# A change to a kernel

A Trainium2 kernel in raw Bass. Each change is traced through the code before it is run; then its result is given, and at the end why.

## The inputs

The reference program's inputs, by name, type and shape:

~~~text
x: float32 [6250, 128]
src: int32 [200000]
dst: int32 [200000]
edge_attr_64: float32 [200000, 64]
edge_type_8: int32 [200000]
edge_weight: float32 [200000]
L0_gnn_W: float32 [128, 128]
L0_gnn_b: float32 [128]
L1_gnn_node_proj_w: float32 [128, 128]
L1_gnn_node_proj_b: float32 [128]
L1_gnn_edge_W: float32 [2, 8, 128, 128]
L1_gnn_edge_b: float32 [2, 8, 128]
L1_gnn_gru_wih: float32 [2, 384, 128]
L1_gnn_gru_whh: float32 [2, 384, 128]
L1_gnn_gru_bih: float32 [2, 384]
L1_gnn_gru_bhh: float32 [2, 384]
L1_gnn_out_w: float32 [128, 128]
L1_gnn_out_b: float32 [128]
L2_gnn_W: float32 [8, 128, 16]
L2_gnn_a: float32 [8, 32, 1]
L2_gnn_ln_gamma: float32 [128]
L2_gnn_ln_beta: float32 [128]
L3_gnn_global_state: float32 [64]
L3_gnn_Wm1: float32 [128, 256]
L3_gnn_bm1: float32 [128]
L3_gnn_Wm2: float32 [128, 128]
L3_gnn_bm2: float32 [128]
L3_gnn_Wu1: float32 [128, 320]
L3_gnn_bu1: float32 [128]
L3_gnn_Wu2: float32 [128, 128]
L3_gnn_bu2: float32 [128]
L3_gnn_ln_g: float32 [128]
L3_gnn_ln_b: float32 [128]
~~~

## The kernel

This version passes the check below. Parts that the changes do not touch are left out, as marked.

~~~python
from contextlib import ExitStack
import concourse.bass as bass
from concourse import mybir
F32 = mybir.dt.float32
BF16 = mybir.dt.bfloat16
I32 = mybir.dt.int32
U8 = mybir.dt.uint8
U32 = mybir.dt.uint32
ALU = mybir.AluOpType
ACT = mybir.ActivationFunctionType
AX = mybir.AxisListType.X
ds = bass.ds
P = 128
D = 128
N = 6250
E = 200000
NT = -(-N // P)
NPAD = NT * P
NLAST = N - (NT - 1) * P
TC = 7
NCH = NT // TC
CW = TC * P
# ... lines 23 to 30 stand in the diff
H = 8
HD = 16
ED = 64
ACCW = NPAD + P
FAR = 1000000
# ... lines 36 to 44 left out
NB = NT * P
BK = 2 * NT
# ... lines 47 to 56 stand in the diff
    def step(self, ins):
        ins.then_inc(self.sem, 1)
        self.n += 1
        self.eng.wait_ge(self.sem, self.base + self.n)
def passed(eng, tick):
    eng.sem_inc(tick, 1)
def over(ap, n):
# ... lines 64 to 74 stand in the diff
    items_d = dram("items_d", [KCAP, 4], I32)
    src_d = dram("src_d", [P, NG * GC], I32)
    row_d = dram("row_d", [P, NG * GC], I32)
    gcn_d = dram("gcn_d", [NPAD, D])
# ... lines 79 to 85 left out
    wgt_d = dram("wgt_d", [P, NG * GC])
# ... lines 87 to 90 left out
    def sb(ctx, name, shape, dt=F32):
        return ctx.enter_context(nc.sbuf_tensor(name, shape, dt))
    def ps(ctx, name, shape):
        return ctx.enter_context(nc.psum_tensor(name, shape, F32))
    in_stage = []
    def sems(prefix, names):
        made = [nc.alloc_semaphore(name=f"{prefix}_{n}") for n in names.split()]
        in_stage.extend(made)
        return made
# ... lines 100 to 103 left out
    with ExitStack() as whole:
        tick = whole.enter_context(nc.semaphore("tick"))
        X = sb(whole, "X", [P, NPAD])
        HB = sb(whole, "HB", [P, NPAD])
        acc = sb(whole, "acc", [P, ACCW])
        dstI = sb(whole, "dstI", [P, NG * GC], I32)
# ... lines 110 to 112 left out
        ident = sb(whole, "ident", [P, P])
        ones = sb(whole, "ones", [P, P])
        wt_late = sb(whole, "wt_late", [P, (NW - W_HEADS) * P])
        w0 = sb(whole, "w0", [P, D])
        wall = sb(whole, "wall", [P, D])
        wa = sb(whole, "wa", [P, 2 * H])
        wcomb = sb(whole, "wcomb", [P, D])
        bias = sb(whole, "bias", [P, 11, D])
        bcol = sb(whole, "bcol", [P, 32])
# ... lines 122 to 132 left out
        S = sb(whole, "S", [P, NT, 2 * H])
# ... lines 134 to 138 left out
        C_PROJ, C_IH, C_HH, C_RZ = 0, 1, 7, 13
        nsum = sb(whole, "nsum", [P, 1])
        early = whole.enter_context(ExitStack())
        wt_early = sb(early, "wt_early", [P, W_HEADS * P])
        parts = early.enter_context(ExitStack())
        FLD = sb(parts, "FLD", [P, NG, 5, GC], BF16)
        KEY0 = sb(parts, "KEY0", [P, NG * GC])
        first = parts.enter_context(ExitStack())
        wgt = sb(first, "wgt", [P, NG * GC])
        def W(i, n=1):
# ... lines 149 to 308 stand in the diff
                    own.step(V.tensor_tensor(out=bias[:, B_U1, :], in0=bias[:, B_U1, :], in1=sps[:, 256:384], op=ALU.add))
                    own.step(V.tensor_copy(bias[:, B_V, :], sps[:, 384:512]))
                    dve.sem_inc(minis, 1)
                    dve.wait_ge(mini, 2)
                    own.step(V.tensor_copy(wcomb[:], sps[:, 0:128]))
        def turn_tiles(pe, out_ps, in_sb):
            for t in range(TC):
                mm = pe.transpose(out_ps[:, t * P:(t + 1) * P], in_sb[:, t * P:(t + 1) * P], ident[:])
            return mm
        def times(pe, out_ps, tiles_sb, w, width=D):
            for t in range(TC):
                mm = pe.matmul(out_ps[:, t * width:(t + 1) * width], tiles_sb[:, t * P:(t + 1) * P], w, start=True, stop=True)
            return mm
        def norm(dve, own, r, sq, st, var_ready, rooted, turn, n, k):
# ... lines 323 to 328 left out
            V.tensor_scalar(st[:, TC:2 * TC], st[:, TC:2 * TC], 1.0 / D, EPS, ALU.mult, ALU.add).then_inc(var_ready, 1)
# ... lines 330 to 333 left out
        def root(act, st, var_ready, rooted, turn, n, k):
            act.wait_ge(var_ready, turn * n + (k + 1))
            act.activation(st[:, TC:2 * TC], st[:, TC:2 * TC], ACT.Sqrt).then_inc(rooted, 1)
        def tiles3(ap):
            return ap.rearrange("p (t f) -> p t f", f=D)
        with ExitStack() as ctx:
# ... lines 340 to 354 left out
            last = acc[:, 4 * CW + NG * GC:][:, 3 * P:4 * P]
            tt = sb(ctx, "tt", [P, 3])
            ttI = sb(ctx, "ttI", [P, 1], I32)
            tps = ps(ctx, "tps", [P, 2, P])
            cps = ps(ctx, "cps", [P, 8])
            lps = ps(ctx, "lps", [P, P])
# ... lines 361 to 372 stand in the diff
                    pool.iota(kk[:], [[1, KCAP]], base=0, channel_multiplier=0,
                              allow_small_or_imprecise_dtypes=True).then_inc(iotas, 1)
                    pool.iota(kcol[:], [[P, KT]], base=0, channel_multiplier=1,
                              allow_small_or_imprecise_dtypes=True).then_inc(iotas, 1)
                    pool.iota(kf[:], [[SL, KCAP // SL + 1]], base=0, channel_multiplier=0,
                              allow_small_or_imprecise_dtypes=True).then_inc(iotas, 1)
                    own = Chain(pool, split)
                    wg3, wr3 = (w.rearrange("p (g c) -> p g c", c=GC) for w in (wgt[:], wr))
                    own.step(nc.gpsimd.tensor_copy(FLD[:, :, 2, :], wg3))
                    own.step(nc.gpsimd.tensor_tensor(out=wr3, in0=wg3, in1=FLD[:, :, 2, :], op=ALU.subtract))
                    own.step(nc.gpsimd.tensor_copy(FLD[:, :, 3, :], wr3))
                    own.step(nc.gpsimd.tensor_tensor(out=wr3, in0=wr3, in1=FLD[:, :, 3, :], op=ALU.subtract))
# ... lines 385 to 399 stand in the diff
                    own.step(V.tensor_copy(dstF[:], dstI[:]))
                    own.step(V.tensor_copy(identb[:], ident[:]))
                    own.step(V.tensor_copy(onesb[:], ones[:]))
                    own.step(V.tensor_tensor(out=trib[:], in0=iota_row[:], in1=iota_col[:].to_broadcast([P, P]), op=ALU.is_gt))
# ... lines 404 to 411 left out
                    dve.wait_ge(turned, 1)
# ... lines 413 to 426 left out
                    dve.wait_ge(iotas, 3)
                    own.step(V.tensor_scalar(sel[0:NG], kk[0:NG], gm[0:NG, 3:4], None, ALU.is_lt))
                    V.scalar_tensor_tensor(out=sel[0:NG], in0=kk[0:NG], scalar=gm[0:NG, 4:5], in1=sel[0:NG],
                                           op0=ALU.is_ge, op1=ALU.mult).then_inc(sels, 1)
# ... lines 431 to 440 left out
                    dve.sem_inc(table, 1)
# ... lines 442 to 461 left out
                @block.tensor
# ... lines 463 to 476 stand in the diff
                    pe.transpose(tps[:, 1, :], mm_[:, 1, :], ident[:]).then_inc(turned, 1)
# ... lines 478 to 486 left out
                    pe.transpose(lps[:], last, ident[:]).then_inc(lastt, 1)
                    pe.wait_ge(tcol, 1)
                    pe.transpose(lps[0:1, 0:NCH], tt[0:NCH, 1:2], ident[0:NCH, 0:NCH])
                    pe.transpose(lps[0:1, NCH:2 * NCH], tt[0:NCH, 2:3], ident[0:NCH, 0:NCH]).then_inc(trow, 1)
                    x_times_w(4, NCH)
                @block.sync
                def _(sp):
                    sp.wait_ge(table, 1)
                    sp.dma_start(items_d.rearrange("(k p) c -> p k c", p=P), itI[:]).then_inc(stored, 16)
                    sp.wait_ge(stored, 16)
        first.close()
        RECS = X[:, 0:5 * NTP * NT // 2].bitcast(BF16).rearrange("p (f b) -> p f b", f=5)
        with ExitStack() as ctx:
            ctx.callback(end_stage)
            itm = sb(ctx, "prep_itm", [P, SL, 4], I32)
# ... lines 502 to 546 left out
            with nc.Block() as block:
# ... lines 548 to 778 left out
                def _(pe):
# ... lines 780 to 830 left out
                    for q in range(NTQ):
                        if q >= 2:
                            pe.wait_ge(copied, q - 1)
# ... lines 834 to 840 left out
                    pe.matmul(over_all, nsum[:], ones[:, 0:1], start=True, stop=True).then_inc(totalled, 1)
# ... lines 842 to 848 left out
        def aggregate(name, table, index, stage, rest=None, attr=False, sl=SL):
            to = turns_o if rest else turns_to[:, (sl // SL - 1) * (NCH + 1):(sl // SL) * (NCH + 1)]
            weighted, factored = rest == "weights", rest == "factors"
            with ExitStack() as ctx:
                ctx.callback(end_stage)
                G = sb(ctx, f"{name}_G", [P, sl, GC, D])
# ... lines 855 to 857 left out
                itm = sb(ctx, f"{name}_itm", [P, sl, 4], I32)
                hs = sl // 2
                PS = ps(ctx, f"{name}_PS", [P, 8, 512])
# ... lines 861 to 864 left out
                gathered = sems(name, " ".join(f"gathered{s}" for s in range(sl)))
                items_in = sems(name, "items_in0 items_in1")
                idx_in, picked, added, product, oh_ready, chain, rows_ready, acc_ready, done = sems(
                    name, "idx_in picked added product oh_ready chain rows_ready acc_ready done")
                if rest:
                    dst2 = sb(ctx, f"{name}_dst2", [P, NG * GC], I32)
                    dsts_in, = sems(name, "dsts_in")
                if weighted:
                    wgt = sb(ctx, f"{name}_wgt", [P, NG * GC])
                if factored:
                    exs = sb(ctx, f"{name}_exs", [P, sl, GC * H])
# ... lines 876 to 893 stand in the diff
                    def _(sp):
# ... lines 895 to 897 left out
                        if weighted:
                            sp.dma_start(wgt[:], wgt_d).then_inc(dsts_in, 16)
                        n = sp.value_load(to[0:1, NCH:NCH + 1], min_val=1, max_val=KCAP // sl)
                        with sp.Fori(0, n) as i:
                            for s in range(sl):
# ... lines 903 to 912 left out
                                if attr:
                                    if s % hs == 0:
# ... lines 915 to 943 stand in the diff
                                turns(act, to, c, items)
                            run.scalar(act, c)
                    @block.gpsimd
                    def _(pool):
                        pool.wait_ge(idx_in, 16)
                        n = pool.value_load(to[0:1, NCH:NCH + 1], min_val=1, max_val=KCAP // sl)
                        with pool.Fori(0, n) as i:
# ... lines 951 to 957 left out
                            for s in range(sl):
# ... lines 959 to 962 left out
                                for c in range(GC):
                                    pool.indirect_dma_start(
                                        G[:, s, c, :], None, table,
                                        bass.IndirectOffsetOnAxis(ap=rid[:, s, c:c + 1].bitcast(U32), axis=0)
                                    ).then_inc(gathered[s], 16)
                                if s + 1 < sl and not (s + 1) % hs:
                                    pick(s + 1)
# ... lines 970 to 977 stand in the diff
                            first = 1
                            dve.wait_ge(chain, first)
                        else:
                            dve.wait_ge(dsts_in, 32 if weighted else 16)
                        def items(i):
# ... lines 983 to 997 left out
                            def own_part(s):
                                if factored:
                                    dve.wait_ge(gathered[s], i * 16 * GC + 16 * GC)
                                    dve.wait_ge(ex_in[s], i * 32 + 32)
                                    V.tensor_tensor(out=G[:, s].rearrange("p c (h j) -> p (c h) j", h=H),
                                                    in0=G[:, s].rearrange("p c (h j) -> p (c h) j", h=H),
                                                    in1=over(exs[:, s], HD),
                                                    op=ALU.mult).then_inc(rows_ready, 1)
# ... lines 1006 to 1015 stand in the diff
                                k = i * sl + s
# ... lines 1017 to 1019 left out
                                col = dve.value_load(itm[0:1, s, 1:2], min_val=0, max_val=N - 1)
                                dve.wait_ge(product, k + 1)
# ... lines 1022 to 1029 left out
                            run.vector(dve, c)
                            dve.wait_ge(done, c + 1)
# ... lines 1032 to 1061 stand in the diff
                                    pe.wait_ge(rows_ready, k + 1)
                                pe.wait_ge(added, k + sl - 1)
                                for c in range(GC):
                                    mm = pe.matmul(wp[s % 2], G[:, s, c, :], OH[:, s % 2, c, :], start=c == 0, stop=c == GC - 1)
                                mm.then_inc(product, 1)
# ... lines 1067 to 1071 left out
        def block_pass(name, recd=None):
            gcn = name == "gcn"
            with ExitStack() as ctx:
# ... lines 1075 to 1089 left out
                U = len(HU)
                W2 = 2 * U
                first_of = [sum(HU[:u]) for u in range(U)]
                rows_in = sems(name, "rows_in0 rows_in1")
                ex_in = sems(name, "ex_in0 ex_in1")
                chain, scaled, stored, part, rest, hotT, hotD, got, weighed, added, taken, back = sems(
                    name, "chain scaled stored part rest hotT hotD got weighed added taken back")
                with nc.Block() as block:
                    @block.sync
                    def _(sp):
                        if gcn:
                            sp.wait_ge(rest, 2 * NCH)
                        else:
                            for c in range(NCH):
                                sp.wait_ge(scaled, c + 1)
                                sp.dma_start(heads_d[c * CW:(c + 1) * CW].rearrange("(t p) f -> p t f", p=P),
                                             tiles3(HB[:, c * CW:(c + 1) * CW])).then_inc(stored, 16)
# ... lines 1107 to 1116 left out
                            sp.wait_ge((rows_in if gcn else ex_in)[ip], 16 * (NTP // 2))
                        if gcn:
# ... lines 1119 to 1127 stand in the diff
                        dve.sem_inc(weighed, W2)
# ... lines 1129 to 1196 left out
                    def _(act):
                        act.sem_inc(taken, 1)
                        for a in range(3):
                            for c in range(NCH):
                                at = slice(c * CW, (c + 1) * CW)
                                if a:
                                    act.wait_ge(rest, (a - 1) * NCH + c + 1)
                                elif not gcn:
                                    act.wait_ge(scaled, c + 1)
                                act.copy(H3[:, a, at], (acc if a else HB)[:, at]).then_inc(part, 1)
                        with act.Fori(0, NTP) as i:
                            act.wait_ge(added, i * U + U + 2)
                            act.copy(acc[:, ds(i * P, P)], accp).then_inc(taken, 1)
# ... lines 1210 to 1248 left out
        def banks(PS, b, n=CW):
            return PS[:, b:b + 2].rearrange("p a n -> p (a n)")[:, 0:n]
        HW_ = CW // 2
# ... lines 1252 to 1571 left out
                def _(pool):
                    pool.iota(real[:], [[P, NT]], base=0, channel_multiplier=1,
                              allow_small_or_imprecise_dtypes=True).then_inc(iotas, 1)
# ... lines 1575 to 1605 left out
                def _(pe):
                    pe.wait_ge(maxed, 1)
                    pe.transpose(mp[0:2 * H, :], mx[:], ident[:]).then_inc(turned, 1)
                    pe.wait_ge(diag, 1)
                    pe.matmul(bp[:], ones[0:2 * H, :], dg[:], start=True, stop=True).then_inc(spread, 1)
                @block.sync
                def _(sp):
                    for f, rec in enumerate((recS, recD[:])):
                        sp.dma_start(rec, rec_d[:, f, :]).then_inc(recs_in, 16)
                    sp.wait_ge(tables, 1)
                    sp.dma_start(att_d.rearrange("(t p) s -> p t s", p=P), A[:]).then_inc(stored, 16)
                    sp.dma_start(sj_d[0:NPAD].rearrange("(t p) s -> p t s", p=P),
                                 J3[:, 0:NT].rearrange("p t a s -> p t (a s)")).then_inc(stored, 16)
                    sp.dma_start(sj_d[NPAD:ACCW], zr[:]).then_inc(stored, 16)
                    sp.wait_ge(stored, 48)
                    sp.wait_ge(recs_in, 32)
# ... lines 1622 to 1630 left out
        def block_attention(name):
            with ExitStack() as ctx:
                ctx.callback(end_stage)
                U, NI = len(AU), NTP // 2
# ... lines 1635 to 1648 left out
                XP = ps(ctx, f"{name}_XP", [P, 6, 512])
# ... lines 1650 to 1659 left out
                    def _(sp):
                        with sp.Fori(0, NI) as n:
                            for ip in range(2):
                                sp.wait_ge(hotT, n * W2 + (ip + 1) * U)
                                sp.dma_start(rowsb[:, ip].rearrange("p f n -> p (f n)"),
                                             slot_d[ds(n * 2 + ip, 1)].rearrange("i f j r -> i (f j r)").to_broadcast([P, 2 * NB])
                                             ).then_inc(rows_in[ip], 16)
                        for ip in range(2):
                            sp.wait_ge(rows_in[ip], 16 * NI)
# ... lines 1669 to 1888 left out
                    def _(pool):
                        n = pool.value_load(turns_o[0:1, NCH:NCH + 1], min_val=1, max_val=KCAP // sl)
                        with pool.Fori(0, n) as i:
                            for s in range(sl):
                                pool.wait_ge(idx_ready[s], i * 16 + 16)
                                passed(pool, tick)
                                for c in range(GC):
                                    pool.indirect_dma_start(
                                        G[:, s, c, :], None, att_d,
                                        bass.IndirectOffsetOnAxis(ap=idx[:, s, c:c + 1].bitcast(U32), axis=0)
                                    ).then_inc(gathered[s], 16)
# ... lines 1900 to 1991 left out
        _, (n_rounds,) = nc.values_load_multi_w_load_instructions(rounds[:], min_val=0, max_val=ROUNDS,
                                                                   bass_reorder=False)
        with nc.If(n_rounds > 0):
# ... lines 1995 to 2000 left out
                    def _(dve):
                        own = Chain(dve, ends)
                        own.step(V.tensor_copy(b_now, rows(sj_ends[:, 0:H], NT)))
                        own.step(V.tensor_copy(b_hi, rows(sj_ends[:, 0:H], NT)))
                        own.step(V.tensor_scalar(b_lo, rows(sj_ends[:, H:2 * H], NT), -1.0, None, ALU.mult))
            with nc.Fori(0, ROUNDS):
                with ExitStack() as ctx:
                    ctx.callback(end_stage)
                    chain, drawn, stored = sems("draw", "chain drawn stored")
                    with nc.Block() as block:
# ... lines 2011 to 2032 left out
                        def _(sp):
                            sp.wait_ge(drawn, 1)
                            sp.dma_start(att_d.rearrange("(t p) s -> p t s", p=P), A[:]).then_inc(stored, 16)
                            sp.wait_ge(stored, 16)
# ... lines 2037 to 2039 left out
        block_pass("heads", recd=recD[:])
# ... lines 2041 to 2059 stand in the diff
    build(nc, *args)
    r = _run(nc, [arrays], core_ids=[0])
    return r.results[0]["out_0"]
~~~

## The check

Each version is built for the chip and then run in the instruction-level simulator with its race detector on. The run must end, and the outputs must be finite and agree with the reference within bounds. A version can fail by a data race, a semaphore race, a deadlock, NaN or inf, wrong values, a read of memory that it has not written, or a refusal by the build. The simulator fills memory that was never written with NaN and refuses most reads of bytes that still belong to an earlier tile. The race detector takes semaphore waits and drains, with what follows from them, as order. Queue order serves between TensorE's matmuls and transposes, except in the row-tile case below; on another engine it does not order a compute instruction's write after an earlier compute instruction's read, whatever the distance. It also counts as data races, when nothing orders them, two engines on one PSUM bank and 32-partition quadrant, reads included; two matmuls from different row tiles of one tiling mode into one bank and quadrant; and two Pool instructions in which different Q7 cores both read or both write the same 16 partitions, the cores being counted from each operand's start partition. A wait on an engine's compute instruction covers its earlier compute instructions. Most reads of SBUF or PSUM bytes last written under another tensor's name are refused, padding included.

## Change 1, to the kernel above

~~~diff
--- before.py
+++ after.py
@@ -23,8 +23,6 @@
 GC = 14
 GE = GC * P
 NG = -(-E // GE)
-PLAST = (E - (NG - 1) * GE) // GC
-CLAST = (E - (NG - 1) * GE) % GC
 SL = 4
 FS = 2
 T = 8
@@ -47,10 +45,11 @@
 MISS = 100000.0
 AU = [17, 16, 16]
 HU = [12, 12, 12, 13]
-assert NT == NCH * TC and NG <= P and CLAST > 0
+assert NT == NCH * TC and NG <= P and GC % 2 == 0
 W_PROJ, W_EDGE, W_IH, W_HH, W_OUT, W_HEADS, W_M1X, W_M1E, W_M1G, W_U1X, W_U1A, W_U1G, W_U2 = (
-    0, 1, 17, 23, 29, 30, 31, 32, 33, 34, 35, 36, 37)
-NW = 40
+    0, 1, 17, 23, 29, 30, 31, 32, 34, 35, 36, 37, 38)
+NW = 39
+NCOL = 50
 class Chain:
     def __init__(self, eng, sem, per_turn=0, turn=0):
         self.eng, self.sem, self.n, self.base = eng, sem, 0, turn * per_turn
@@ -64,11 +63,7 @@
     return ap.unsqueeze(2).to_broadcast([ap.shape[0], ap.shape[1], n])
 def rows(ap, n):
     return ap.unsqueeze(1).to_broadcast([ap.shape[0], n, ap.shape[1]])
-def build(nc, x, src, dst, edge_attr_64, edge_type_8, edge_weight, L0_gnn_W, L0_gnn_b, L1_gnn_node_proj_w,
-          L1_gnn_node_proj_b, L1_gnn_edge_W, L1_gnn_edge_b, L1_gnn_gru_wih, L1_gnn_gru_whh, L1_gnn_gru_bih,
-          L1_gnn_gru_bhh, L1_gnn_out_w, L1_gnn_out_b, L2_gnn_W, L2_gnn_a, L2_gnn_ln_gamma, L2_gnn_ln_beta,
-          L3_gnn_global_state, L3_gnn_Wm1, L3_gnn_bm1, L3_gnn_Wm2, L3_gnn_bm2, L3_gnn_Wu1, L3_gnn_bu1,
-          L3_gnn_Wu2, L3_gnn_bu2, L3_gnn_ln_g, L3_gnn_ln_b, out):
+def build(nc, x, xT, src, dst, edge_type, edge_weight, edge_attr, wpack, mats, rowpack, colpack, out):
     V = nc.vector
     def dram(name, shape, dt=F32):
         return nc.dram_tensor(name, shape, dt, kind="Internal").ap()
@@ -149,160 +144,81 @@
             return wt_early[:, i * P:(i + n) * P] if i < W_HEADS else wt_late[:, (i - W_HEADS) * P:(i - W_HEADS + n) * P]
         with ExitStack() as ctx:
             ctx.callback(end_stage)
-            ws = sb(ctx, "ws", [P, NW * P])
             wm2 = sb(ctx, "wm2", [P, D])
             srcI = sb(ctx, "srcI", [P, NG * GC], I32)
             typI = sb(ctx, "typI", [P, NG * GC], I32)
             rowI = sb(ctx, "rowI", [P, NG * GC], I32)
             tmpI = sb(ctx, "tmpI", [P, NG * GC], I32)
-            acol = sb(ctx, "acol", [P, 2])
-            a_blk = sb(ctx, "a_blk", [P, 2 * H])
-            hmask = sb(ctx, "hmask", [P, H])
-            h8 = sb(ctx, "h8", [P, H])
-            gcol = sb(ctx, "gcol", [ED, 1])
-            bm2c = sb(ctx, "bm2c", [P, 1])
+            cols = sb(ctx, "cols", [P, NCOL])
             vecs = sb(ctx, "vecs", [P, 2, P])
-            wps = ps(ctx, "wps", [P, 2, 512])
             sps = ps(ctx, "sps", [P, 512])
-            fill, x_in, edges_in, w_in, small_in, iotas, wtp, wtc, mini, minis, made, chain, rowed = sems(
-                "setup", "fill x_in edges_in w_in small_in iotas wtp wtc mini minis made chain rowed")
+            x_in, src_in, dst_in, typ_in, wgt_in, w_in, small_in, iotas, mini, minis, made, chain, rowed, stored = sems(
+                "setup", "x_in src_in dst_in typ_in wgt_in w_in small_in iotas mini minis made chain rowed stored")
             with nc.Block() as block:
-                w_loads = []
-                def wload(slot, ap, n=1, view=None):
-                    w_loads.append((slot, ap, n))
-                wload(W_PROJ, L1_gnn_node_proj_w)
-                for l in range(2):
-                    w_loads.append((W_EDGE + 8 * l, L1_gnn_edge_W[l].rearrange("t d h -> d t h"), 8))
-                    w_loads.append((W_IH + 3 * l, L1_gnn_gru_wih[l].rearrange("(k d) h -> d k h", k=3), 3))
-                    w_loads.append((W_HH + 3 * l, L1_gnn_gru_whh[l].rearrange("(k d) h -> d k h", k=3), 3))
-                wload(W_OUT, L1_gnn_out_w)
-                wload(W_M1X, L3_gnn_Wm1[:, 0:D])
-                wload(W_U1X, L3_gnn_Wu1[:, 0:D])
-                wload(W_U1A, L3_gnn_Wu1[:, D:2 * D])
-                wload(W_U2, L3_gnn_Wu2)
-                half_loads = [
-                    (W_M1E * P, L3_gnn_Wm1[:, D:D + ED]), (W_M1E * P + ED, L3_gnn_Wm1[:, D:D + ED]),
-                    (W_M1G * P, L3_gnn_Wm1[:, D + ED:D + 2 * ED]), (W_U1G * P, L3_gnn_Wu1[:, 2 * D:2 * D + ED])]
-                bias_loads = [L0_gnn_b, L1_gnn_out_b, L2_gnn_ln_gamma, L2_gnn_ln_beta, L3_gnn_bm1, L3_gnn_bu1,
-                              L3_gnn_bu2, L3_gnn_ln_g, L3_gnn_ln_b, L3_gnn_bm2]
-                col_loads = [(C_PROJ, 1, L1_gnn_node_proj_b.rearrange("(p a) -> p a", a=1))]
-                for l in range(2):
-                    col_loads.append((C_IH + 3 * l, 3, L1_gnn_gru_bih[l].rearrange("(k p) -> p k", k=3)))
-                    col_loads.append((C_HH + 3 * l, 3, L1_gnn_gru_bhh[l].rearrange("(k p) -> p k", k=3)))
-                NWL = len(w_loads) + len(half_loads) + 1
-                NSL = 4 + len(bias_loads) + len(col_loads)
                 @block.sync
                 def _(sp):
-                    sp.wait_ge(fill, 6)
-                    body = E // GE * GE
-                    for tile, array in ((dstI, dst), (srcI, src), (typI, edge_type_8), (wgt, edge_weight)):
-                        sp.dma_start(tile[:, 0:(NG - 1) * GC].rearrange("p (g c) -> p g c", c=GC),
-                                     array[0:body].rearrange("(g p c) -> p g c", p=P, c=GC)).then_inc(edges_in, 16)
-                        sp.dma_start(tile[0:PLAST, (NG - 1) * GC:],
-                                     array[body:body + PLAST * GC].rearrange("(p c) -> p c", c=GC)).then_inc(edges_in, 16)
-                        sp.dma_start(tile[PLAST:PLAST + 1, (NG - 1) * GC:(NG - 1) * GC + CLAST],
-                                     array[body + PLAST * GC:E].unsqueeze(0)).then_inc(edges_in, 16)
-                    sp.dma_start(X[:, 0:NPAD - P].rearrange("p (t f) -> p t f", f=D),
-                                 x[0:NPAD - P, :].rearrange("(t p) f -> p t f", p=P)).then_inc(x_in, 16)
-                    sp.dma_start(X[0:NLAST, NPAD - P:], x[NPAD - P:N, :]).then_inc(x_in, 16)
-                    for slot, ap, n in w_loads:
-                        view = ws[:, slot * P:(slot + n) * P]
-                        sp.dma_start(view if n == 1 else view.rearrange("p (n h) -> p n h", n=n), ap).then_inc(w_in, 16)
-                    for col, ap in half_loads:
-                        sp.dma_start(ws[:, col:col + ED], ap).then_inc(w_in, 16)
-                    sp.dma_start(wm2[:], L3_gnn_Wm2).then_inc(w_in, 16)
-                    sp.dma_start(w0[:], L0_gnn_W).then_inc(small_in, 16)
-                    sp.dma_start(wall[:].rearrange("i (h j) -> i h j", h=H),
-                                 L2_gnn_W.rearrange("h i j -> i h j")).then_inc(small_in, 16)
-                    for b, ap in enumerate(bias_loads):
-                        sp.dma_start(bias[:, b, :], ap.unsqueeze(0).to_broadcast([P, D])).then_inc(small_in, 16)
-                    sp.dma_start(gcol[:], L3_gnn_global_state.rearrange("(p a) -> p a", a=1)).then_inc(small_in, 16)
-                    sp.dma_start(bm2c[:], L3_gnn_bm2.rearrange("(p a) -> p a", a=1)).then_inc(small_in, 16)
-                    with nc.allow_non_contiguous_dma("a few columns of biases"):
-                        for col, n, ap in col_loads:
-                            sp.dma_start(bcol[:, col:col + n], ap).then_inc(small_in, 16)
-                        for t in range(2):
-                            for h in range(H):
-                                sp.dma_start(acol[h * HD:(h + 1) * HD, t:t + 1],
-                                             L2_gnn_a[h, t * HD:(t + 1) * HD, :]).then_inc(small_in, 16)
-                    sp.wait_ge(edges_in, 12 * 16)
-                    for table, tile in ((src_d, srcI), (wgt_d, wgt), (row_d, rowI)):
-                        if tile is rowI:
-                            sp.wait_ge(rowed, 1)
-                        sp.dma_start(table, tile[:]).then_inc(edges_in, 16)
-                    sp.wait_ge(edges_in, 15 * 16)
-                    sp.wait_ge(x_in, 32)
+                    sp.dma_start(srcI[:], src).then_inc(src_in, 16)
+                    sp.dma_start(dstI[:], dst).then_inc(dst_in, 16)
+                    sp.dma_start(typI[:], edge_type).then_inc(typ_in, 16)
+                    sp.dma_start(wgt[:], edge_weight).then_inc(wgt_in, 16)
+                    sp.dma_start(HB[:], xT).then_inc(x_in, 16)
+                    sp.dma_start(w0[:], mats[:, 0:D]).then_inc(small_in, 16)
+                    sp.dma_start(cols[:], colpack).then_inc(small_in, 16)
+                    sp.dma_start(wall[:], mats[:, D:2 * D]).then_inc(small_in, 16)
+                    sp.dma_start(bias[:, 0:10, :].rearrange("p a n -> p (a n)"), rowpack.to_broadcast([P, 10 * D])).then_inc(small_in, 16)
+                    sp.dma_start(wm2[:], mats[:, 2 * D:3 * D]).then_inc(w_in, 16)
+                    sp.dma_start(wt_late[:], wpack[:, W_HEADS * P:NW * P]).then_inc(w_in, 16)
+                    sp.dma_start(wt_early[:], wpack[:, 0:W_HEADS * P]).then_inc(w_in, 16)
+                    sp.wait_ge(src_in, 16)
+                    sp.dma_start(src_d, srcI[:]).then_inc(stored, 16)
+                    sp.wait_ge(wgt_in, 16)
+                    sp.dma_start(wgt_d, wgt[:]).then_inc(stored, 16)
+                    sp.wait_ge(rowed, 1)
+                    sp.dma_start(row_d, rowI[:]).then_inc(stored, 16)
+                    sp.wait_ge(stored, 3 * 16)
+                    sp.wait_ge(x_in, 16)
                 @block.gpsimd
                 def _(pool):
                     pool.iota(iota_row[:], [[1, P]], base=0, channel_multiplier=0,
                               allow_small_or_imprecise_dtypes=True).then_inc(iotas, 1)
                     pool.iota(iota_colI[:], [[0, 1]], base=0, channel_multiplier=1).then_inc(iotas, 1)
-                    pool.iota(h8[:], [[-HD, H]], base=0, channel_multiplier=1,
-                              allow_small_or_imprecise_dtypes=True).then_inc(iotas, 1)
-                    pool.memset(X[:, NPAD - P:], 0.0).then_inc(fill, 1)
-                    pool.memset(dstI[:, (NG - 1) * GC:], FAR).then_inc(fill, 1)
-                    pool.memset(srcI[:, (NG - 1) * GC:], 0).then_inc(fill, 1)
-                    pool.memset(typI[:, (NG - 1) * GC:], 0).then_inc(fill, 1)
-                    pool.memset(wgt[:, (NG - 1) * GC:], 0.0).then_inc(fill, 1)
-                    pool.memset(ws[:], 0.0).then_inc(fill, 1)
                 @block.tensor
                 def _(pe):
-                    pe.wait_ge(w_in, 16 * NWL)
-                    pe.wait_ge(made, 1)
+                    pe.wait_ge(w_in, 16 * 3)
                     pe.wait_ge(made, 2)
-                    for q in range(NW // 4):
-                        if q >= 2:
-                            pe.wait_ge(wtc, q - 1)
-                        for j in range(4):
-                            mm = pe.transpose(wps[:, q % 2, j * P:(j + 1) * P], ws[:, (4 * q + j) * P:(4 * q + j + 1) * P],
-                                              ident[:])
-                        mm.then_inc(wtp, 1)
-                    pe.wait_ge(wtc, NW // 4)
-                    pe.wait_ge(made, 3)
-                    pe.matmul(sps[:, 0:16], W(W_HEADS), a_blk[:], start=True, stop=True)
+                    pe.matmul(sps[:, 0:16], W(W_HEADS), cols[:, 32:32 + 2 * H], start=True, stop=True)
                     pe.matmul(sps[:, 128:256], vecs[0:ED, 0, :], W(W_M1G)[0:ED, :], start=True, stop=True)
                     pe.matmul(sps[:, 256:384], vecs[0:ED, 0, :], W(W_U1G)[0:ED, :], start=True, stop=True)
                     pe.matmul(sps[:, 384:512], vecs[:, 1, :], W(W_U1A), start=True, stop=True).then_inc(mini, 1)
                     pe.wait_ge(minis, 1)
                     pe.matmul(sps[:, 0:128], wm2[:], W(W_U1A), start=True, stop=True).then_inc(mini, 1)
-                @block.scalar
-                def _(act):
-                    for q in range(NW // 4):
-                        act.wait_ge(wtp, q + 1)
-                        for j in range(0, 4, 2):
-                            cp = act.copy(W(4 * q + j, 2), wps[:, q % 2, j * P:(j + 2) * P])
-                        cp.then_inc(wtc, 1)
                 @block.vector
                 def _(dve):
                     own = Chain(dve, chain)
-                    dve.wait_ge(iotas, 3)
+                    dve.wait_ge(iotas, 2)
                     own.step(V.tensor_copy(iota_col[:], iota_colI[:]))
                     own.step(V.memset(ones[:], 1.0))
                     V.tensor_tensor(out=ident[:], in0=iota_row[:], in1=iota_col[:].to_broadcast([P, P]),
                                     op=ALU.is_equal).then_inc(made, 1)
-                    dve.wait_ge(small_in, 16 * (2 + len(bias_loads) + 2 + len(col_loads) + 2 * H))
-                    dve.wait_ge(w_in, 16 * NWL)
-                    V.tensor_copy(ws[:, W_HEADS * P:(W_HEADS + 1) * P], wall[:]).then_inc(made, 1)
-                    own.step(V.tensor_scalar(hmask[:], h8[:], 0.0, None, ALU.is_ge))
-                    own.step(V.tensor_scalar(h8[:], h8[:], float(HD), None, ALU.is_lt))
-                    own.step(V.tensor_tensor(out=hmask[:], in0=hmask[:], in1=h8[:], op=ALU.mult))
-                    for t in range(2):
-                        own.step(V.tensor_scalar(a_blk[:, t * H:(t + 1) * H], hmask[:], acol[:, t:t + 1], None, ALU.mult))
-                    own.step(V.tensor_scalar(vecs[0:ED, 0, :], ones[0:ED, :], gcol[:, 0:1], None, ALU.mult))
-                    own.step(V.tensor_scalar(vecs[:, 1, :], ones[:], bm2c[:, 0:1], None, ALU.mult))
-                    V.tensor_tensor(out=bcol[:, C_RZ:C_RZ + 6], in0=bcol[:, C_IH:C_IH + 6], in1=bcol[:, C_HH:C_HH + 6],
-                                    op=ALU.add).then_inc(made, 1)
-                    dve.wait_ge(edges_in, 12 * 16)
-                    V.scalar_tensor_tensor(out=rowI[:], in0=srcI[:], scalar=float(T), in1=typI[:],
-                                           op0=ALU.mult, op1=ALU.add).then_inc(rowed, 1)
-                    dve.wait_ge(rowed, 1)
-                    own.step(V.tensor_single_scalar(typI[:], srcI[:], 7, op=ALU.arith_shift_right))
+                    dve.wait_ge(src_in, 16)
+                    dve.wait_ge(dst_in, 16)
+                    own.step(V.tensor_single_scalar(rowI[:], srcI[:], 7, op=ALU.arith_shift_right))
                     own.step(V.tensor_single_scalar(tmpI[:], dstI[:], 7, op=ALU.arith_shift_right))
-                    own.step(V.scalar_tensor_tensor(out=KEY0[:], in0=tmpI[:], scalar=float(NT), in1=typI[:],
+                    own.step(V.scalar_tensor_tensor(out=KEY0[:], in0=tmpI[:], scalar=float(NT), in1=rowI[:],
                                                     op0=ALU.mult, op1=ALU.add))
                     for f, ends in enumerate((srcI, dstI)):
                         own.step(V.tensor_single_scalar(tmpI[:], ends[:], P - 1, op=ALU.bitwise_and))
                         own.step(V.tensor_scalar(FLD[:, :, f, :], tmpI[:].rearrange("p (g c) -> p g c", c=GC), 1.0, None, ALU.add))
+                    dve.wait_ge(typ_in, 16)
+                    V.scalar_tensor_tensor(out=rowI[:], in0=srcI[:], scalar=float(T), in1=typI[:],
+                                           op0=ALU.mult, op1=ALU.add).then_inc(rowed, 1)
+                    dve.wait_ge(small_in, 16 * 4)
+                    own.step(V.tensor_copy(bcol[:], cols[:, 0:32]))
+                    own.step(V.tensor_scalar(vecs[0:ED, 0, :], ones[0:ED, :], cols[0:ED, 48:49], None, ALU.mult))
+                    own.step(V.tensor_scalar(vecs[:, 1, :], ones[:], cols[:, 49:50], None, ALU.mult))
+                    V.tensor_tensor(out=bcol[:, C_RZ:C_RZ + 6], in0=bcol[:, C_IH:C_IH + 6], in1=bcol[:, C_HH:C_HH + 6],
+                                    op=ALU.add).then_inc(made, 1)
+                    dve.wait_ge(made, 2)
                     dve.wait_ge(mini, 1)
                     own.step(V.tensor_copy(wa[:], sps[:, 0:16]))
                     own.step(V.tensor_tensor(out=bias[:, B_M1, :], in0=bias[:, B_M1, :], in1=sps[:, 128:256], op=ALU.add))
@@ -361,12 +277,9 @@
             ips = ps(ctx, "ips", [P, KT, 4])
             iotas, mins, turned, nwin, cums, sels, itp, table, stored, chain, lastm, lastt, tcol, trow = sems(
                 "items", "iotas mins turned nwin cums sels itp table stored chain lastm lastt tcol trow")
-            xs = acc[:, 0:2 * CW].rearrange("p (a n) -> p a n", a=2)
-            xT = acc[:, 2 * CW:4 * CW].rearrange("p (a n) -> p a n", a=2)
             wr = acc[:, 4 * CW:4 * CW + NG * GC]
-            xp = ps(ctx, "xp", [P, CW])
-            hp = ps(ctx, "hp", [P, CW])
-            staged, xturned, xcopied, product, taken, split = sems("h", "staged xturned xcopied product taken split")
+            hp = ps(ctx, "hp", [P, 2, 1024])
+            product, taken, split = sems("h", "product taken split")
             with nc.Block() as block:
                 @block.gpsimd
                 def _(pool):
@@ -385,15 +298,9 @@
                     own.step(nc.gpsimd.tensor_copy(FLD[:, :, 4, :], wr3))
                 @block.scalar
                 def _(act):
-                    for c in range(2):
-                        act.copy(xs[:, c], X[:, c * CW:(c + 1) * CW]).then_inc(staged, 1)
                     for c in range(NCH):
-                        act.wait_ge(xturned, c + 1)
-                        act.copy(xT[:, c % 2], xp[:]).then_inc(xcopied, 1)
-                        if c + 2 < NCH:
-                            act.copy(xs[:, c % 2], X[:, (c + 2) * CW:(c + 3) * CW]).then_inc(staged, 1)
                         act.wait_ge(product, c + 1)
-                        act.copy(HB[:, c * CW:(c + 1) * CW], hp[:]).then_inc(taken, 1)
+                        act.copy(HB[:, c * CW:(c + 1) * CW], hp[:, c % 2, 0:CW]).then_inc(taken, 1)
                 @block.vector
                 def _(dve):
                     own = Chain(dve, chain)
@@ -463,14 +370,9 @@
                 def _(pe):
                     def x_times_w(c0, c1):
                         for c in range(c0, c1):
-                            pe.wait_ge(staged, c + 1)
-                            if c >= 1:
-                                pe.wait_ge(xcopied, c)
-                            turn_tiles(pe, xp, xs[:, c % 2]).then_inc(xturned, 1)
-                            pe.wait_ge(xcopied, c + 1)
-                            if c >= 1:
-                                pe.wait_ge(taken, c)
-                            times(pe, hp, xT[:, c % 2], w0[:]).then_inc(product, 1)
+                            if c >= 2:
+                                pe.wait_ge(taken, c - 1)
+                            times(pe, hp[:, c % 2], HB[:, c * CW:(c + 1) * CW], w0[:]).then_inc(product, 1)
                     x_times_w(0, 1)
                     pe.wait_ge(mins, 1)
                     pe.transpose(tps[:, 0, :], mm_[:, 0, :], ident[:])
@@ -876,18 +778,10 @@
                     ex_in = sems(name, " ".join(f"ex_in{s}" for s in range(sl)))
                 dst_of = dst2 if rest else dstI
                 if attr:
-                    at_ = sb(ctx, f"{name}_at", [P, sl, GC, ED])
-                    atT = sb(ctx, f"{name}_atT", [P, GC // 2, P])
-                    tp = PS[:, 0:2].rearrange("p a n -> p (a n)")[:, 0:GC // 2 * P].rearrange("p (q n) -> p q n", n=P)
-                    ep = [PS[:, 2 + 2 * a:4 + 2 * a].rearrange("p a n -> p (a n)")[:, 0:GC // 2 * P].rearrange(
-                        "p (q n) -> p q n", n=P) for a in range(2)]
+                    at_ = sb(ctx, f"{name}_at", [P, sl, GC // 2, P])
+                    ep = PS[:, 0:4].rearrange("p b (h n) -> p (b h) n", h=2)[:, 0:GC // 2]
                     attr_in = sems(name, " ".join(f"attr_in{s}" for s in range(sl)))
-                    turned, copied, ep_ready, summed, at_zeroed = sems(
-                        name, "at_turned at_copied ep_ready summed at_zeroed")
-                    full = (NG - 1) * GE
-                    at_rows = edge_attr_64[0:full, :].rearrange("(g p c) f -> g p (c f)", p=P, c=GC)
-                    at_last = edge_attr_64[full:full + PLAST * GC, :].rearrange("(p c) f -> p (c f)", c=GC)
-                    at_rest = edge_attr_64[full + PLAST * GC:E, :].rearrange("(p c) f -> p (c f)", c=CLAST)
+                    ep_ready, summed = sems(name, "ep_ready summed")
                 run = stage(ctx, name, PS, buf, st, acc_ready, done)
                 with nc.Block() as block:
                     @block.sync
@@ -915,29 +809,15 @@
                                         sp.wait_ge(items_in[s // hs], i * 16 + 16)
                                         passed(sp, tick)
                                     g = sp.value_load(itm[0:1, s, 2:3], min_val=0, max_val=NG - 1)
-                                    sp.wait_ge(at_zeroed, 1)
-                                    with sp.If(g < NG - 1):
-                                        g = sp.value_load(itm[0:1, s, 2:3], min_val=0, max_val=NG - 2)
-                                        sp.dma_start(at_[:, s].rearrange("p c f -> p (c f)"),
-                                                     at_rows[ds(g, 1)].rearrange("a p f -> (a p) f")).then_inc(attr_in[s], 32)
-                                    with sp.Else():
-                                        at = at_[:, s].rearrange("p c f -> p (c f)")
-                                        sp.dma_start(at[0:PLAST], at_last).then_inc(attr_in[s], 16)
-                                        sp.dma_start(at[PLAST:PLAST + 1, 0:CLAST * ED], at_rest).then_inc(attr_in[s], 16)
+                                    sp.dma_start(at_[:, s].rearrange("p q n -> p (q n)"),
+                                                 edge_attr[ds(g, 1)].rearrange("a p n -> (a p) n")).then_inc(attr_in[s], 16)
                         run.sync(sp)
                     @block.scalar
                     def _(act):
                         def items(i):
-                            def attr_copy(s):
-                                act.wait_ge(turned, i * sl + s + 1)
-                                act.copy(atT[:], tp).then_inc(copied, 1)
-                            attr_copy(0)
-                            attr_copy(1)
                             for s in range(sl):
                                 act.wait_ge(summed, i * sl + s + 1)
                                 act.activation(G[:, s], G[:, s], ACT.Relu).then_inc(rows_ready, 1)
-                                if s + 2 < sl:
-                                    attr_copy(s + 2)
                         run.before(act)
                         with act.Fori(0, NCH) as c:
                             if attr:
@@ -970,8 +850,6 @@
                     @block.vector
                     def _(dve):
                         dve.sem_inc(added, sl)
-                        if attr:
-                            V.memset(at_[:], 0.0).then_inc(at_zeroed, 1)
                         first = 0
                         if not rest:
                             V.memset(acc[:], 0.0).then_inc(chain, 1)
@@ -1006,10 +884,8 @@
                                 if attr:
                                     dve.wait_ge(gathered[s], i * 16 * GC + 16 * GC)
                                     dve.wait_ge(ep_ready, i * sl + s + 1)
-                                    for a in range(2):
-                                        ga = G[:, s].rearrange("p (q a) f -> p q a f", a=2)[:, :, a, :]
-                                        last = V.tensor_tensor(out=ga, in0=ga, in1=ep[a], op=ALU.add)
-                                    last.then_inc(summed, 1)
+                                    ga = G[:, s].rearrange("p (q a) f -> p q (a f)", a=2)
+                                    V.tensor_tensor(out=ga, in0=ga, in1=ep, op=ALU.add).then_inc(summed, 1)
                             one_hot(0)
                             own_part(0)
                             for s in range(sl):
@@ -1032,30 +908,18 @@
                     @block.tensor
                     def _(pe):
                         def items(i):
-                            def attr_turn(s):
-                                pe.wait_ge(attr_in[s], i * 32 + 32)
-                                for c in range(GC // 2):
-                                    mm = pe.transpose(tp[:, c, :], at_[:, s, 2 * c:2 * c + 2].rearrange("p a f -> p (a f)"),
-                                                      ident[:])
-                                mm.then_inc(turned, 1)
                             def attr_product(s):
-                                pe.wait_ge(copied, i * sl + s + 1)
-                                for c in range(GC):
-                                    h = c % 2 * ED
-                                    mm = pe.matmul(ep[c % 2][:, c // 2, :], atT[h:h + ED, c // 2, :],
-                                                   W(W_M1E)[h:h + ED, :], start=True, stop=True)
+                                pe.wait_ge(attr_in[s], i * 16 + 16)
+                                for q in range(GC // 2):
+                                    mm = pe.matmul(ep[:, q, :], at_[:, s, q, :], W(W_M1E, 2), start=True, stop=True)
                                 mm.then_inc(ep_ready, 1)
                             if attr:
-                                attr_turn(0)
                                 attr_product(0)
-                                attr_turn(1)
                             for s in range(sl):
                                 k = i * sl + s
                                 if attr and s + 1 < sl:
                                     pe.wait_ge(summed, k + 1)
                                     attr_product(s + 1)
-                                    if s + 2 < sl:
-                                        attr_turn(s + 2)
                                 pe.wait_ge(gathered[s], i * 16 * GC + 16 * GC)
                                 pe.wait_ge(oh_ready, k + 1)
                                 if factored or attr:
@@ -1119,9 +983,8 @@
                             sp.wait_ge(hotT, NTP * U + W2)
                             sp.dma_start(tiles3(HB[:]), gcn_d.rearrange("(t p) f -> p t f", p=P)).then_inc(back, 16)
                             sp.wait_ge(hotD, NTP * U)
-                            sp.dma_start(tiles3(X[:, 0:NPAD - P]), x[0:NPAD - P, :].rearrange("(t p) f -> p t f", p=P)).then_inc(back, 16)
-                            sp.dma_start(X[0:NLAST, NPAD - P:], x[NPAD - P:N, :]).then_inc(back, 16)
-                            sp.wait_ge(back, 48)
+                            sp.dma_start(X[:], x).then_inc(back, 16)
+                            sp.wait_ge(back, 32)
                     @block.vector
                     def _(dve):
                         dve.sem_inc(hotT, W2)
@@ -2041,19 +1904,71 @@
         aggregate("gat_edges", heads_d, src_d, gat_end, rest="factors", sl=FS)
         gat.close()
         aggregate("mpnn_edges", msg_d, src_d, mpnn_end, attr=True, sl=SL)
-_INS = ['x', 'src', 'dst', 'edge_attr_64', 'edge_type_8', 'edge_weight', 'L0_gnn_W', 'L0_gnn_b', 'L1_gnn_node_proj_w',
-        'L1_gnn_node_proj_b', 'L1_gnn_edge_W', 'L1_gnn_edge_b', 'L1_gnn_gru_wih', 'L1_gnn_gru_whh', 'L1_gnn_gru_bih',
-        'L1_gnn_gru_bhh', 'L1_gnn_out_w', 'L1_gnn_out_b', 'L2_gnn_W', 'L2_gnn_a', 'L2_gnn_ln_gamma', 'L2_gnn_ln_beta',
-        'L3_gnn_global_state', 'L3_gnn_Wm1', 'L3_gnn_bm1', 'L3_gnn_Wm2', 'L3_gnn_bm2', 'L3_gnn_Wu1', 'L3_gnn_bu1',
-        'L3_gnn_Wu2', 'L3_gnn_bu2', 'L3_gnn_ln_g', 'L3_gnn_ln_b']
+_INS = ['x', 'xT', 'src', 'dst', 'edge_type', 'edge_weight', 'edge_attr', 'wpack', 'mats', 'rowpack', 'colpack']
+def by_partition(np, a, fill):
+    full = np.full(NG * GE, fill, dtype=a.dtype)
+    full[0:E] = a
+    return full.reshape(NG, P, GC).transpose(1, 0, 2).reshape(P, NG * GC)
+def lay_out(np, x, src, dst, edge_attr_64, edge_type_8, edge_weight, L0_gnn_W, L0_gnn_b, L1_gnn_node_proj_w,
+            L1_gnn_node_proj_b, L1_gnn_edge_W, L1_gnn_edge_b, L1_gnn_gru_wih, L1_gnn_gru_whh, L1_gnn_gru_bih,
+            L1_gnn_gru_bhh, L1_gnn_out_w, L1_gnn_out_b, L2_gnn_W, L2_gnn_a, L2_gnn_ln_gamma, L2_gnn_ln_beta,
+            L3_gnn_global_state, L3_gnn_Wm1, L3_gnn_bm1, L3_gnn_Wm2, L3_gnn_bm2, L3_gnn_Wu1, L3_gnn_bu1,
+            L3_gnn_Wu2, L3_gnn_bu2, L3_gnn_ln_g, L3_gnn_ln_b):
+    f32 = np.float32
+    nodes = np.zeros((NPAD, D), f32)
+    nodes[0:N] = x
+    attr = np.zeros((NG * GE, ED), f32)
+    attr[0:E] = edge_attr_64
+    w = np.zeros((P, NW, P), f32)
+    w[:, W_PROJ] = L1_gnn_node_proj_w.T
+    for l in range(2):
+        for t in range(T):
+            w[:, W_EDGE + 8 * l + t] = L1_gnn_edge_W[l, t].T
+        for k in range(3):
+            w[:, W_IH + 3 * l + k] = L1_gnn_gru_wih[l, k * D:(k + 1) * D].T
+            w[:, W_HH + 3 * l + k] = L1_gnn_gru_whh[l, k * D:(k + 1) * D].T
+    w[:, W_OUT] = L1_gnn_out_w.T
+    heads = L2_gnn_W.transpose(1, 0, 2).reshape(D, D)
+    w[:, W_HEADS] = heads.T
+    w[:, W_M1X] = L3_gnn_Wm1[:, 0:D].T
+    for a in range(2):
+        w[a * ED:(a + 1) * ED, W_M1E + a] = L3_gnn_Wm1[:, D:D + ED].T
+    w[0:ED, W_M1G] = L3_gnn_Wm1[:, D + ED:].T
+    w[:, W_U1X] = L3_gnn_Wu1[:, 0:D].T
+    w[:, W_U1A] = L3_gnn_Wu1[:, D:2 * D].T
+    w[0:ED, W_U1G] = L3_gnn_Wu1[:, 2 * D:].T
+    w[:, W_U2] = L3_gnn_Wu2.T
+    col = np.zeros((P, NCOL), f32)
+    col[:, 0] = L1_gnn_node_proj_b
+    for l in range(2):
+        col[:, 1 + 3 * l:4 + 3 * l] = L1_gnn_gru_bih[l].reshape(3, P).T
+        col[:, 7 + 3 * l:10 + 3 * l] = L1_gnn_gru_bhh[l].reshape(3, P).T
+    for t in range(2):
+        for h in range(H):
+            col[h * HD:(h + 1) * HD, 32 + t * H + h] = L2_gnn_a[h, t * HD:(t + 1) * HD, 0]
+    col[0:ED, 48] = L3_gnn_global_state
+    col[:, 49] = L3_gnn_bm2
+    return {
+        'x': nodes.reshape(NT, P, D).transpose(1, 0, 2).reshape(P, NPAD),
+        'xT': nodes.T,
+        'src': by_partition(np, src, 0), 'dst': by_partition(np, dst, FAR),
+        'edge_type': by_partition(np, edge_type_8, 0), 'edge_weight': by_partition(np, edge_weight, 0.0),
+        'edge_attr': attr.reshape(NG, P, GC // 2, 2, ED).transpose(0, 3, 4, 2, 1).reshape(NG, P, GC // 2 * P),
+        'wpack': w.reshape(P, NW * P),
+        'mats': np.concatenate([L0_gnn_W, heads, L3_gnn_Wm2], axis=1),
+        'rowpack': np.concatenate([L0_gnn_b, L1_gnn_out_b, L2_gnn_ln_gamma, L2_gnn_ln_beta, L3_gnn_bm1, L3_gnn_bu1,
+                                   L3_gnn_bu2, L3_gnn_ln_g, L3_gnn_ln_b, L3_gnn_bm2])[None, :],
+        'colpack': col,
+    }
 def kernel(**inputs):
     import concourse.bacc as _bacc
     import numpy as _np
     from concourse.bass_utils import run_bass_kernel_spmd as _run
     nc = _bacc.Bacc("TRN2", target_bir_lowering=False, num_devices=1)
+    laid = lay_out(_np, **{name: _np.asarray(a) for name, a in inputs.items()})
     arrays, args = {}, []
     for name in _INS:
-        a = _np.ascontiguousarray(inputs[name])
+        a = _np.ascontiguousarray(laid[name])
         arrays[f"in_{name}"] = a
         args.append(nc.dram_tensor(f"in_{name}", a.shape, mybir.dt.from_np(a.dtype), kind="ExternalInput").ap())
     args.append(nc.dram_tensor("out_0", (N, D), F32, kind="ExternalOutput").ap())
~~~

### Trace

1. Hunks in order.
 - Constants: PLAST and CLAST go, W_M1E takes two slots, NW is 39, NCOL is 50.
 - `build` takes packed inputs.
 - Setup: direct loads into HB, cols, wt_early, wt_late and bias; new semaphores; no weight transposes; X is not loaded.
 - Items stage: xs, xT and xp go, `hp` is [P, 2, 1024], PE reads HB.
 - `aggregate`, attr branch: `at_` is [P, sl, 7, P], `ep` covers PS banks 0 to 3, attr_in counts 16, and turned/copied/at_zeroed go.
 - gcn `block_pass`: X reloaded by one DMA, `back` reaches 32.
 - Host: `lay_out`, `by_partition`, `_INS`.

2. Weight slots. HEADS=30, M1X=31, M1E=32 and 33, M1G=34, U1X=35, U1A=36, U1G=37, U2=38, so NW=39. `wt_late` is 9*128=1152 columns and `wpack[:, W_HEADS * P:NW * P]` is 3840 to 4992, also 1152. `wt_early` takes 3840. Each old slot held the PE transpose of the array; `lay_out` stores `.T`. HEADS: `wall` was laid as i,(h j), and `heads` is the same, with `heads.T` in the slot. M1G and U1G fill rows 0:64, the rows that `W(W_M1G)[0:ED, :]` reads. All agree.

3. Columns. bcol 0 is proj, 1 to 6 IH, 7 to 12 HH; C_RZ=13 to 18 is computed after the copy of `cols[:, 0:32]`. The head matrix puts a[h, t*16+j] at row 16h+j, column 32+8t+h, equal to the old mask times acol. Columns 48 and 49 are global state and bm2. The ten row vectors come in the old `bias_loads` order, 1280 wide, into `bias[:, 0:10, :]`.

4. Setup counts. small_in has w0, cols, wall, bias: 64, and DVE waits 16*4. w_in has wm2, wt_late, wt_early: 48, and PE waits 48. Can PE read cols or vecs too early? `made` becomes 1 at ident and 2 at the C_RZ add; DVE reaches the second only after small_in and two completed `own.step`s, and PE waits `made` 2. Two iotas are produced and DVE waits 2. Each partial-count danger named by the Trainium skill for DMAs sharing a semaphore is absent, since every shared one is waited for only at its full total. `stored` is 3*16. x_in and wgt_in are waited for by SP, typ_in by DVE.

5. rowI reuse. It first holds src>>7, read by the KEY0 step, which completes through the chain. The later `scalar_tensor_tensor(out=rowI...)` follows completed steps and typ_in, and increments rowed. SP stores row_d after rowed 1. Nothing writes rowI afterwards. FLD fields 0 and 1 depend only on src and dst, both waited for.

6. Edge order. NG is 112, padded length 200704. `reshape(NG, P, GC).transpose(1, 0, 2)` gives partition p, column g*14+c for edge g*1792+p*14+c, the old mapping. Padding is FAR for dst and 0 elsewhere, as the memsets gave.

7. Items product. HB holds nodes.T, 128 by 6272. The lhsT tile is [feature, node], the same as the old transposed tile. PE at c=0 and c=1 takes hp halves 0 and 1; at c=2 it waits taken 1, when half 0 is copied; at c=6 it waits taken 5, chunk 4 copied. Does ACT overwrite HB before PE has read it? ACT writes chunk c after product c+1, and PE's other chunks are disjoint. Each half is 4096 bytes, two banks; tile t=3 ends at byte 2048 and t=4 starts the next bank. ACT reading one half and PE writing the other use different banks.

8. PSUM space. Old xp and hp each needed 3584 bytes, two banks each with bank rounding; hp now takes 8192 bytes, four banks. The old xp could only hold 512-byte tiles without crossing banks if it was bank aligned, so the total is unchanged.

9. Unloaded X. The printed items-stage readers of X, the `xs` copies, are gone. RECS is the same tensor X; its bytes must be written by the prep stage before use, and those lines are left out. It ends below column 6144 if NTP is 50, which fits the old code's reliance on a surviving zero pad. gcn then loads all of X from a [P, NPAD] array with zero padding, after the same hotD wait. `back` gets two increments of 16 and the wait is 32. The unprinted use of HB or X as scratch cannot be decided.

10. Attribute data. Host axes become g, a, f, q, p, so `at_[:, s, q, :]` is [(a f), p]: K=128, M=128. `W(W_M1E, 2)` has Wm1 part in rows 0:64 for columns 0:128 and rows 64:128 for columns 128:256. Output columns are (a h), matching `G` viewed as q,(a f) for c=2q+a. `ep` cells are 256 fp32, two per bank, 7 of 8 used; none crosses a bank. Each matmul is start and stop, so clearing a bank's bits harms no sum. The add has one PSUM input, which VectorE allows.

11. Attribute loads. g is at most 111 and edge_attr has 112 groups; [1, P, 896] becomes [P, 896]. One increment of 16 per slot and item; PE waits i*16+16. The whole slot is written, so at_zeroed is unnecessary. Reload of slot s after PE's read: PE reads slot s before product s. SP waits items_in of the next trip, whose own guard lies in left-out lines; PE's read is now no later relative to product than the old transpose.

12. Single `ep` buffer. Trip i=0: PE writes product 0, DVE adds, summed 1; PE waits summed k+1=1 before attr_product(1). At s=2 it waits summed 3, then writes slot 3. At the next trip attr_product(0) has no summed wait. Is the write racing DVE's last read? PE earlier waited rows_ready k+1 at s=3, which ACT raises only after summed 4. That line closes it. For deadlock: ep_ready 1 frees DVE, summed 1 frees PE and ACT, and rows_ready 1 frees product; `added` starts at 4, and k=2 needs 5, after item 0. No cycle appears.

13. Chunk boundary. The old tp wrote banks 0 and 1 straight after attr_in; banks 2 to 5 waited for `copied`, hence for ACT to be through `run.scalar` of the previous chunk. Now banks 2 and 3 are written without that wait. Could a reader of the final stage still be on them? The Trainium skill says two engines on one bank and quadrant collide. The stage's banks, its closing waits and PE's lines after `mm.then_inc(product, 1)` are left out, so this stays open without a shown fault. The banks used are a subset of 0 to 5, so `wp` is not hit.

14. Interface. `_INS` matches the order of `build`; dtypes stay int32 and fp32. `at_` stays 14336 bytes, and atT and ws go, so space shrinks.

15. Weighing: no printed line gives a fault. The riskiest access is the `ep` write in banks 0 to 3; within items it is closed by `pe.wait_ge(rows_ready, k + 1)` and `pe.wait_ge(summed, k + 1)`, while across chunks a bank race in unseen lines is the remaining doubt. A pass is forecast.

Verdict before the run: it passes the check (chance of passing: 73 in 100).

### Result

The version passed the check. It also gave the right result on a Trainium2 chip.

## Why change 1 passed

A near version failed with a data race:

~~~text
PsumBankConflict: PSUM bank conflict (core 0): PE WRITE(hp) and the earlier Activation READ(hp) both use PSUM bank 5, partitions 0-31, and nothing orders them: the earlier instruction is Activation instruction #1 and engine PE is only synchronized with Activation instructions through #0.
Prior Instruction I-181 : ACT TensorCopy wait:S[h_product]>=1 out=[dt.float32@HB_set:[[6272, 128], [1, 896]]] in=[dt.float32@hp_set:[[1792, 128], [1, 896]]]  update:S[h_taken]++1
[cut]
~~~

From that version to this one:

~~~diff
--- before.py
+++ after.py
@@ -279,5 +279,5 @@
                 "items", "iotas mins turned nwin cums sels itp table stored chain lastm lastt tcol trow")
             wr = acc[:, 4 * CW:4 * CW + NG * GC]
-            hp = ps(ctx, "hp", [P, 2, CW])
+            hp = ps(ctx, "hp", [P, 2, 1024])
             product, taken, split = sems("h", "product taken split")
             with nc.Block() as block:
@@ -301,5 +301,5 @@
                     for c in range(NCH):
                         act.wait_ge(product, c + 1)
-                        act.copy(HB[:, c * CW:(c + 1) * CW], hp[:, c % 2]).then_inc(taken, 1)
+                        act.copy(HB[:, c * CW:(c + 1) * CW], hp[:, c % 2, 0:CW]).then_inc(taken, 1)
                 @block.vector
                 def _(dve):
~~~

The place most open to breakage is the double-buffered `hp`. PE waits for a copy only under `if c >= 2`, with `pe.wait_ge(taken, c - 1)`, so chunk 1's matmuls have no wait on ACT's copy of chunk 0. That is sound only if the halves share no PSUM bank.

The line that ensures it is `hp = ps(ctx, "hp", [P, 2, 1024])`: each half is 4096 bytes, exactly two 2 KiB banks. ACT copies only `hp[:, c % 2, 0:CW]`.

The near version had `[P, 2, CW]`. CW is 896, so half 0 covers bytes 0 to 3583 and half 1 bytes 3584 to 7167. Bytes 2048 to 4095 are one bank holding the end of half 0 and tile 0 of half 1. The message names a PE write of `hp` and ACT's read of it (I-181, `wait:S[h_product]>=1`) on bank 5, unordered. The message does not give the PE write's index, but the code does: chunk 0's writes come before the copy, chunks from 2 on wait for `taken`, and tile 0 is chunk 1's only tile in a bank that this copy reads. If `hp` starts at bank 4, bank 5 is that shared bank.

The rule that two engines may not meet on one bank and quadrant, reads included, comes from the check, the message and the Trainium skill's PSUM page. The bytes do not overlap; the bank does.

The trace in hindsight. The forecast was right. Step 7 decided it: it gave each half 4096 bytes and two banks, and traced `taken` for chunks 2 and 6.

Step 8 is false in "could only hold 512-byte tiles without crossing banks if it was bank aligned": a start at any multiple of 512 bytes suffices, as half 1 at 3584 in the near version shows.

Step 11 is false in "no later relative to product than the old transpose": `attr_turn(s + 2)` read slots 2 and 3 two items ahead, while `attr_product(s + 1)` reads them one item ahead. The new read is later, though still before the slot's own product.

Step 4 miscounts: three `own.step`s, not two, stand between the small_in wait and the second `made`.

Step 9's "if NTP is 50" is a guess; that constant is not printed. Steps 9, 11 and 13 rest on left-out lines: the prep writes of X, the guard on slot reload, and the final stage's banks. The simulator pass settles them for the checker; the chip's right result adds only that its output was right.

To carry over. When a PSUM tensor is split into halves for two engines with no wait between them, compute each half's byte range and check that none shares a 2 KiB bank; disjoint columns are not enough.
